# A change to a kernel

A Trainium2 kernel in raw Bass. Each change is traced through the code before it is run; then its result is given, and at the end why.

## The inputs

From the reference program:

~~~python
kernel_name = 'mk_conv_preact_d2_conv_nhwc192_r2_d35baf'
~~~

The reference program's inputs, by name, type and shape:

~~~text
x: float32 [2, 128, 128, 96]
L0_conv_w_qkv: float32 [1, 1, 96, 288]
L0_conv_b_qkv: float32 [288]
L0_conv_w_dw: float32 [3, 3, 1, 288]
L0_conv_b_dw: float32 [288]
L0_conv_temperature: float32 [1, 4, 1, 1]
L0_conv_w_out: float32 [1, 1, 96, 96]
L0_conv_b_out: float32 [96]
~~~

## The kernel

This version passes the check below. Parts that the changes do not touch are left out, as marked.

~~~python
from contextlib import ExitStack
import concourse.bass as bass
from concourse import mybir
ALU = mybir.AluOpType
ACT = mybir.ActivationFunctionType
X = mybir.AxisListType.X
F32 = mybir.dt.float32
F16 = mybir.dt.float16
BF16 = mybir.dt.bfloat16
I32 = mybir.dt.int32
U32 = mybir.dt.uint32
P = 128
B, H, W, C = 2, 128, 128, 96
HEADS = 4
HC = C // HEADS
CV = C + 1
GN = 32
GC = C // GN
TAPS = [(dy, dx) for dy in range(3) for dx in range(3)]
WSCALE = 1024.0
PLANE = W * C
MG = 16
MC = 8
KK = 9
MR = MC * KK
HM, WM = W - 2, C - 2
ROUND = 1.5 * 2.0 ** 23
BIG = 1.0e30
TWO_ONES = 0x3C003C00
PADW = W + 2
XCR = C + 6
QROWS = 32
NQ = H // QROWS
def by_planes(d):
    return d.rearrange("y (x c) -> x y c", c=C)
class Count:
    def __init__(self, eng, sem):
        self.eng, self.sem, self.n = eng, sem, 0
    def done(self, ins):
        self.n += 1
        ins.then_inc(self.sem, 1)
        return self.n
    def then_wait(self, ins):
        self.eng.wait_ge(self.sem, self.done(ins))
def chunk_stats(nc, img, row, stats, q, groups):
    for g in groups:
        last = nc.vector.bn_stats(stats[:, g, bass.ds(q, 1), :].rearrange("p a s -> p (a s)"),
                                  img[:, bass.ds(row, QROWS), GC * g:GC * g + GC])
    return last
def group_stats_local(nc, c, stats, part, dev):
    parts = stats[:].rearrange("p g q (e s) -> p g (q e) s", s=3)
    m, v = parts[:, :, :, 1], parts[:, :, :, 2]
    c.then_wait(nc.vector.tensor_reduce(part[:, 0, :], m, X, ALU.add))
    nc.vector.tensor_reduce(part[:, 1, :], v, X, ALU.add)
    c.then_wait(nc.vector.tensor_scalar(part[:, 0, :], part[:, 0, :], 0.5 / NQ, None, ALU.mult))
    c.then_wait(nc.vector.tensor_tensor(dev[:], m, part[:, 0, :].unsqueeze(2).to_broadcast([P, GN, 2 * NQ]),
                                        ALU.subtract))
    c.then_wait(nc.vector.tensor_tensor(dev[:], dev[:], dev[:], ALU.mult))
    c.then_wait(nc.vector.tensor_reduce(part[:, 2, :], dev[:], X, ALU.add))
    c.then_wait(nc.vector.scalar_tensor_tensor(part[:, 1, :], part[:, 2, :], float(QROWS * GC // 2),
                                               part[:, 1, :], ALU.mult, ALU.add))
    c.then_wait(nc.vector.tensor_scalar(part[:, 1, :], part[:, 1, :], 1.0 / (H * GC), None, ALU.mult))
def group_stats(nc, dve, c, stats, dev, part, ps, mom, ready, summed, rooted):
    group_stats_local(nc, c, stats, part, dev)
    c.then_wait(nc.vector.tensor_copy(part[:, 3, :], part[:, 0, :]))
    dve.sem_inc(ready, 1)
    dve.wait_ge(summed, 1)
    c.then_wait(nc.vector.tensor_copy(mom[:, 0, :], ps[:, 0, :]))
    c.then_wait(nc.vector.tensor_tensor(part[:, 0, :], part[:, 0, :], mom[:, 0, :], ALU.subtract))
    c.then_wait(nc.vector.tensor_tensor(part[:, 0, :], part[:, 0, :], part[:, 0, :], ALU.mult))
    c.then_wait(nc.vector.tensor_tensor(part[:, 1, :], part[:, 1, :], part[:, 0, :], ALU.add))
    dve.sem_inc(ready, 1)
    dve.wait_ge(rooted, 1)
    c.then_wait(nc.vector.reciprocal(mom[:, 1, :], mom[:, 1, :]))
def group_stats_sums(nc, pe, k, part, ps, ready, summed):
    for step, line in ((0, 3), (1, 1)):
        pe.wait_ge(ready, step + 1)
        nc.tensor.matmul(ps[:, step, :], k["mean_ones"][:, :], part[:, line, :], start=True,
                         stop=True).then_inc(summed, 1)
def group_stats_root(nc, act, k, ps, mom, summed, rooted):
    act.wait_ge(summed, 2)
    nc.scalar.activation(mom[:, 1, :], ps[:, 1, :], ACT.Sqrt, bias=k["eps"][:, 0:1]).then_inc(rooted, 1)
STACKS = 13
def stack_weights(eng, hi, lo, wa, wb, wc, sem):
    def move(dst, src):
        eng.dma_start(dst, src).then_inc(sem, 16)
    by_dx = lambda t, lines, dx: t[lines].rearrange("p (a b) o -> p a b o", b=3)[:, :, dx, :]
    move(wa[0:C], hi[0:C])
    move(wa[C:P], hi[0:32])
    move(wb[0:C], lo[0:C])
    move(wb[C:P], hi[32:64])
    for dx in range(3):
        move(wc[32 * dx:32 * dx + 32], by_dx(hi, slice(64, C), dx))
        move(wc[C + dx:C + dx + 1], by_dx(hi, slice(C, CV), dx))
        move(wc[C + 3 + dx:C + 4 + dx], by_dx(lo, slice(C, CV), dx))
def load_image(eng, x_image, img, loaded, chunks=range(NQ)):
    for q in chunks:
        rows = slice(QROWS * q, QROWS * q + QROWS)
        eng.dma_start(img[:, rows, :], x_image.rearrange("y x c -> x y c")[:, rows, :]).then_inc(loaded[q], 16)
def prepare(nc, k, ins, x, img, img_in):
    with ExitStack() as ctx:
        sb = lambda n, s, d: ctx.enter_context(nc.sbuf_tensor(n, s, d))
        sem = lambda n: ctx.enter_context(nc.semaphore(n))
# ... lines 104 to 111 left out
        ps_wv = ctx.enter_context(nc.psum_tensor("ps_wv", [C, 2, 512], F32))
        weights_in = sem("weights_in")
        zeroed, pooled, made, rounded, turned, dve_own, split, stacked = (
            sem(n) for n in ("pre_zeroed", "pre_pooled", "pre_made", "pre_rounded", "pre_turned", "pre_dve",
                             "pre_split", "pre_stacked"))
        block = ctx.enter_context(nc.Block())
        @block.sync
        def _(sp):
# ... lines 120 to 127 left out
            for h in range(HEADS):
                sp.dma_start(k["temp"][HC * h:HC * h + HC, :],
                             ins["temperature"].rearrange("a h b c -> (a b c) h")[:, h:h + 1]
                             .to_broadcast([HC, 1])).then_inc(weights_in, 16)
            load_image(sp, x[0], img, img_in, range(NQ // 2))
            sp.wait_ge(split, 1)
            stack_weights(sp, wqk_hi, wqk_lo, k["wa"], k["wb"], k["wc"], stacked)
            load_image(sp, x[0], img, img_in, range(NQ // 2, NQ))
            sp.wait_ge(stacked, 16 * STACKS)
        @block.gpsimd
# ... lines 138 to 190 left out
        def _(act):
            act.wait_ge(made, 1)
            nc.scalar.activation(wqk_hi[:], w_full[:, :, 0:2 * C], ACT.Copy, scale=WSCALE).then_inc(rounded, 1)
        @block.tensor
        def _(pe):
            pe.wait_ge(pooled, 1)
            pe.wait_ge(made, 1)
            for t in range(KK):
                last = nc.tensor.transpose(ps_wv[:, t // 5, (t % 5) * CV:(t % 5) * CV + CV],
                                           w_full[:, t, 2 * C:3 * C], k["ident"][0:CV, 0:CV])
            last.then_inc(turned, 1)
ATT_SEMS = ("stat_ready", "stat_summed", "stat_rooted", "a_dve", "padded", "ones_made", "ones_in", "turned",
            "normed", "hi_done", "lo_done", "mom_row", "mom_col", "conv_done", "qk_hi", "qk_lo", "gram_done",
            "gram_out", "att", "att_pe", "att_act", "wf_split", "wf_in", "outs", "evac") \
    + tuple(f"img_in{q}" for q in range(NQ)) + ("rows_ready0", "rows_ready1", "parts_in0", "parts_in1")
def attention(nc, b, k, x, img, x1_dram, x1_out, sems):
    UNITS = H // 4
    PAIRS = H // 2
    MOVES = 6
    with ExitStack() as ctx:
        sb = lambda n, s, d: ctx.enter_context(nc.sbuf_tensor(f"{n}{b}", s, d))
        psum = lambda n, s: ctx.enter_context(nc.psum_tensor(f"{n}{b}", s, F32))
# ... lines 213 to 217 left out
        low = sb("low", [C, 2, 4, PADW], F16)
        part = sb("part", [P, 4, GN], F32)
        mom = sb("mom", [P, 2, GN], F32)
        mom_c = sb("mom_c", [1, 2, C], F32)
        mom_t = sb("mom_t", [C, 2], F32)
# ... lines 223 to 235 left out
        ps_g = [psum(f"ps_g{j}_", [P, 512]) for j in range(2)]
        ps_s = psum("ps_s", [P, 2, GN])
        ps_w = psum("ps_w", [P, 2, 512])
        (stat_ready, stat_summed, stat_rooted, dve_own, padded, ones_made, ones_in, turned, normed, hi_done, lo_done,
         mom_row, mom_col, conv_done, qk_hi, qk_lo, gram_done, gram_out, att, att_pe, att_act, wf_split, wf_in,
         outs, evac) = (
            sems[n] for n in ATT_SEMS[:25])
        img_in = [sems[f"img_in{q}"] for q in range(NQ)]
        rows_ready = [sems[f"rows_ready{j}"] for j in range(2)]
        parts_in = [sems[f"parts_in{j}"] for j in range(2)]
# ... lines 246 to 249 left out
        def _(sp):
            def load_rows(u, s, first=False):
                if not first:
                    sp.wait_ge(turned, u - 1)
                sp.dma_start(rows_in[:, s], xcol[:, bass.ds(u * 4, 4), :]).then_inc(rows_ready[s], 16)
            def spread(u, s):
                sp.wait_ge(lo_done, u + 1)
                rows = bass.ds(u * (4 * PADW) + PADW, 4 * PADW)
                lo = lambda c, d: low[32 * c:32 * c + 32, s].rearrange("p y x -> p (y x)")[:, d:4 * PADW]
                sp.dma_start(flat(xb[0:C])[:, rows], flat(xa[0:C])[:, rows]).then_inc(parts_in[s], 16)
                sp.dma_start(flat(xa[C:P])[:, rows], lo(0, 0)).then_inc(parts_in[s], 16)
                sp.dma_start(flat(xb[C:P])[:, rows], lo(1, 0)).then_inc(parts_in[s], 16)
                for dx in range(3):
                    sp.dma_start(flat(xc[32 * dx:32 * dx + 32])[:, bass.ds(u * (4 * PADW) + PADW, 4 * PADW - dx)],
                                 lo(2, dx)).then_inc(parts_in[s], 16)
# ... lines 265 to 279 left out
            stack_weights(sp, wf_hi, wf_lo, wfa, wfb, wfc, wf_in)
            for q in range(NQ):
                sp.wait_ge(evac, (q + 1) * (QROWS // 4))
                rows = slice(QROWS * q, QROWS * q + QROWS)
                sp.dma_start(by_planes(x1_dram)[:, rows, :], img[:, rows, :]).then_inc(x1_out, 16)
        @block.gpsimd
        def _(pool):
# ... lines 287 to 300 left out
        def _(dve):
            c = Count(dve, dve_own)
            if b == 0:
                for q in range(NQ):
                    dve.wait_ge(img_in[q], 16)
                    last = chunk_stats(nc, img, QROWS * q, k["stats"], q, range(GN))
                c.then_wait(last)
            group_stats(nc, dve, c, k["stats"], k["dev"], part, ps_s, mom, stat_ready, stat_summed, stat_rooted)
            c.then_wait(nc.vector.tensor_copy(mom_c[0:1].rearrange("p m (g j) -> p m g j", j=GC),
                                              mom[0:1].unsqueeze(3).to_broadcast([1, 2, GN, GC])))
            dve.sem_inc(mom_row, 1)
            dve.wait_ge(mom_col, 1)
            c.then_wait(nc.vector.tensor_copy(mom_t[:, :], ps[0][0:C, 0:2]))
            dve.wait_ge(padded, 1)
            def norm(u, s, first=False):
                dve.wait_ge(turned, u + 1)
                if not first:
                    dve.wait_ge(hi_done, u - 1)
                    dve.wait_ge(lo_done, u - 1)
                nc.vector.tensor_scalar(z[:, s, :], ps_w[0:C, s, :], mom_t[:, 0:1], mom_t[:, 1:2], ALU.subtract,
                                        ALU.mult).then_inc(normed, 1)
            def low_part(u, s, first=False):
                dve.wait_ge(hi_done, u + 1)
                if not first:
                    dve.wait_ge(parts_in[s], (u - s) * (8 * MOVES))
                nc.vector.tensor_tensor(low[:, s, :, 1:W + 1], z[:, s, :].rearrange("p (y x) -> p y x", x=W),
                                        xa[0:C, bass.ds(u * 4 + 1, 4), 1:W + 1], ALU.subtract
                                        ).then_inc(lo_done, 1)
            def qk_low(u, s):
                dve.wait_ge(qk_hi, u + 1)
                nc.vector.tensor_tensor(qk[:, s, :, 2 * C:4 * C],
                                        ps[s][:, 0:4 * C].rearrange("p (r o) -> p r o", r=2),
                                        qk[:, s, :, 0:2 * C], ALU.subtract).then_inc(qk_lo, 1)
# ... lines 334 to 377 left out
            def add_rows(u, s):
                dve.wait_ge(outs, u + 1)
                rows = img[:, bass.ds(u * 4, 4), :]
                nc.vector.scalar_tensor_tensor(rows, ps[s][:, 0:4 * C].rearrange("p (y c) -> p y c", c=C),
                                               1.0 / WSCALE, rows, ALU.mult, ALU.add).then_inc(evac, 1)
            if b > 0:
                for q in range(NQ):
                    dve.wait_ge(img_in[q], 16)
            PER = QROWS // 4
            for j in range(PER):
                add_rows(j, j % 2)
            with dve.Fori(1, NQ) as q:
                dve.wait_ge(evac, q * PER)
                for j in range(PER):
                    add_rows(q * PER + j, j % 2)
                    chunk_stats(nc, img, q * QROWS - QROWS, k["stats"], q - 1,
                                range(GN // PER * j, GN // PER * (j + 1)))
            dve.wait_ge(evac, UNITS)
            c.then_wait(chunk_stats(nc, img, H - QROWS, k["stats"], NQ - 1, range(GN)))
        @block.scalar
        def _(act):
            group_stats_root(nc, act, k, ps_s, mom, stat_summed, stat_rooted)
            act.wait_ge(padded, 1)
            def high(u, s):
                act.wait_ge(normed, u + 1)
                nc.scalar.activation(xa[0:C, bass.ds(u * 4 + 1, 4), 1:W + 1],
                                     z[:, s, :].rearrange("p (y x) -> p y x", x=W), ACT.Copy).then_inc(hi_done, 1)
            def qk_high(u, s, first=False):
                act.wait_ge(conv_done, u + 1)
                if not first:
                    act.wait_ge(gram_done, u - 1)
                nc.scalar.activation(qk[:, s, :, 0:2 * C], ps[s][:, 0:4 * C].rearrange("p (r o) -> p r o", r=2),
                                     ACT.Copy).then_inc(qk_hi, 1)
# ... lines 411 to 440 left out
        def _(pe):
            group_stats_sums(nc, pe, k, part, ps_s, stat_ready, stat_summed)
            pe.wait_ge(mom_row, 1)
            for j in range(2):
# ... lines 445 to 447 left out
            def turn(u, s, first=False):
                pe.wait_ge(rows_ready[s], (u - s) * 8 + 16)
                if not first:
                    pe.wait_ge(normed, u - 1)
                for r in range(4):
                    last = nc.tensor.transpose(ps_w[0:C, s, r * W:r * W + W], rows_in[:, s, r, :], k["ident"][:, :])
                last.then_inc(turned, 1)
            def conv(bank, y, rows, wa, wb, wc, n, sem_):
                for r in range(rows):
                    out = bank[:, r * n:r * n + n]
                    for t, (dy, dx) in enumerate(TAPS):
                        row = y + r + dy
                        nc.tensor.matmul(out, xa[:, row, dx:dx + W], wa[:, t, :], start=(t == 0), stop=False)
                        nc.tensor.matmul(out, xb[:, row, dx:dx + W], wb[:, t, :], start=False, stop=False)
                    for dy in range(3):
                        last = nc.tensor.matmul(out, xc[:, y + r + dy, 0:W], wc[:, dy, :],
                                                start=False, stop=(dy == 2))
                last.then_inc(sem_, 1)
            def conv_qk(u, s, first=False):
                if not first:
                    pe.wait_ge(qk_lo, u - 1)
                conv(ps[s], u * 2, 2, k["wa"], k["wb"], k["wc"], 2 * C, conv_done)
            def grams(u, s):
                pe.wait_ge(qk_lo, u + 1)
                for r in range(2):
                    q = lambda j: qk[:, s, r, j * C:j * C + C]
                    mm = lambda out, a, c_: nc.tensor.matmul(out, a, c_, start=False, stop=False,
                                                             skip_group_check=True)
                    mm(ps_g[0][0:C, 0:4 * C], q(1), qk[:, s, r, :])
                    mm(ps_g[1][0:C, 0:C], q(3), q(0))
                    last = mm(ps_g[1][0:C, C:3 * C], q(0),
                              qk[:, s, r, :].rearrange("p (a o) -> p a o", a=2)[:, :, 0:C])
                last.then_inc(gram_done, 1)
            def rows_spread(u, s):
                pe.wait_ge(parts_in[s], (u - s) * (8 * MOVES) + 16 * MOVES)
# ... lines 483 to 527 left out
            def conv_out(u, s, first=False):
                if not first:
                    pe.wait_ge(evac, u - 1)
                conv(ps[s], u * 4, 4, wfa, wfb, wfc, C, outs)
# ... lines 532 to 536 left out
def motif_grams(nc, b, k, img, f_dram, x1_out, pick_dram, att_sems):
    with ExitStack() as ctx:
        sb = lambda n, s, d: ctx.enter_context(nc.sbuf_tensor(f"{n}{b}", s, d))
        psum = lambda n, s: ctx.enter_context(nc.psum_tensor(f"{n}{b}", s, F32))
        sem = lambda n: ctx.enter_context(nc.semaphore(f"{n}{b}"))
        f = sb("f", [P, H, C], F32)
        stage = [sb(f"stage{s}_", [P, 3, MC, C], F32) for s in range(2)]
        patches = [sb(f"patches{s}_", [P, 2, C * 3 * MC], F16) for s in range(2)]
        part = sb("m_part", [P, 4, GN], F32)
        mom = sb("m_mom", [P, 2, GN], F32)
        half = sb("half", [MR, 2, MR], F32)
        g_half = sb("g_half", [MR, MG, MR], F32)
# ... lines 549 to 560 left out
        ps_t = [psum(f"ps_gt{j}_", [P, 512]) for j in range(3)]
        ps_s = psum("ps_gs", [P, 2, GN])
        (ready, summed, rooted, own, sub_done, f_done, hi_done, lo_done, f_out, main_done, half_done,
         a_done, post_pe, post_act, picks, pick_pe, pick_out) = (
            sem(n) for n in ("m_ready", "m_summed", "m_rooted", "m_dve", "m_sub", "m_f", "m_hi", "m_lo",
                             "f_out", "main_done", "half_done", "a_done", "post_pe", "post_act", "picks", "pick_pe",
                             "pick_out"))
        stage_in = [sem(f"stage_in{s}_") for s in range(2)]
        PER = 6
        Q = 4
# ... lines 571 to 577 left out
            def load(g, s, first=False):
                if not first:
                    sp.wait_ge(lo_done, g - 1)
                for ki in range(3):
                    sp.dma_start(stage[s][0:HM, ki], f[ki:ki + HM, bass.ds(g * MC, MC), :]
                                 ).then_inc(stage_in[s], 16)
# ... lines 584 to 599 left out
        def _(pool):
            for q in range(1, Q):
                r = slice(32 * q, 32 * q + 32)
                pool.wait_ge(sub_done, q + 1)
                if q == 1:
                    pool.wait_ge(f_done, 1)
                fg = f[:, r, :].rearrange("p y (g j) -> p y g j", j=GC)
                nc.gpsimd.tensor_tensor(fg, fg, mom[:, 1, :].unsqueeze(1).unsqueeze(3)
                                        .to_broadcast([P, 32, GN, GC]), ALU.mult).then_inc(f_done, 1)
        @block.scalar
        def _(act):
            group_stats_root(nc, act, k, ps_s, mom, summed, rooted)
            def high(i, s, first):
                act.wait_ge(stage_in[s], i * 48 + 48)
                if not first:
                    act.wait_ge(main_done, i * 2 + (s - 1))
                nc.scalar.activation(by_shift(patches[s], 0), stage[s][0:HM], ACT.Copy).then_inc(hi_done, 1)
            def halve(i, s, first):
                act.wait_ge(main_done, i * 2 + (s + 1))
                if not first:
                    act.wait_ge(a_done, i * 2 + (s - 1))
                nc.scalar.activation(half[:, s, :], ps_a[s][0:MR, 0:MR], ACT.Copy, scale=0.5).then_inc(half_done, 1)
            def store(q):
                act.wait_ge(f_done, q + 1)
                r = slice(32 * q, 32 * q + 32)
                act.dma_start(by_planes(f_dram)[:, r, :], f[:, r, :]).then_inc(f_out, 16)
# ... lines 626 to 639 left out
            for step, dst in enumerate((g_turn, g_all)):
                for j in range(3):
                    n = min(PER, MG - PER * j)
                    act.wait_ge(post_pe, 3 * step + j + 1)
                    nc.scalar.activation(dst[:, PER * j:PER * j + n, :],
                                         ps_t[j][0:MR, 0:n * MR].rearrange("p (g r) -> p g r", r=MR),
                                         ACT.Copy).then_inc(post_act, 1)
        @block.tensor
        def _(pe):
            group_stats_sums(nc, pe, k, part, ps_s, ready, summed)
            def grams(i, s, first):
                pe.wait_ge(lo_done, i * 2 + (s + 1))
                if not first:
                    pe.wait_ge(a_done, i * 2 + (s - 1))
                for w in range(WM):
                    cols = slice(3 * MC * w, 3 * MC * w + MR)
                    last = nc.tensor.matmul(ps_a[s][0:MR, 0:2 * MR], patches[s][0:HM, 0, cols],
                                            patches[s][0:HM, :, cols], start=(w == 0), stop=(w == WM - 1))
                last.then_inc(main_done, 1)
# ... lines 659 to 664 left out
            for g in range(MG):
                last = nc.tensor.matmul(ps_t[g // PER][0:MR, (g % PER) * MR:(g % PER) * MR + MR], g_half[:, g, :],
                                        k["order"][:, :], start=True, stop=True)
                if g % PER == PER - 1 or g == MG - 1:
                    last.then_inc(post_pe, 1)
            for g in range(MG):
                if g % PER == 0:
                    pe.wait_ge(post_act, g // PER + 1)
                out = ps_t[g // PER][0:MR, (g % PER) * MR:(g % PER) * MR + MR]
                nc.tensor.matmul(out, g_turn[:, g, :], k["order"][:, :], start=True, stop=False)
                last = nc.tensor.matmul(out, k["order"][:, :], g_turn[:, g, :], start=False, stop=True)
                if g % PER == PER - 1 or g == MG - 1:
                    last.then_inc(post_pe, 1)
            pe.wait_ge(pick_pe, 1)
# ... lines 679 to 683 left out
        def _(dve):
            c = Count(dve, own)
            group_stats(nc, dve, c, k["stats"], k["dev"], part, ps_s, mom, ready, summed, rooted)
            moment = lambda m: mom[:, m, :].unsqueeze(1).unsqueeze(3).to_broadcast([P, 32, GN, GC])
            for q in range(Q):
                r = slice(32 * q, 32 * q + 32)
# ... lines 690 to 694 left out
                    nc.vector.tensor_tensor(fg, fg, moment(1), ALU.mult).then_inc(f_done, 1)
            def low(i, s):
                dve.wait_ge(hi_done, i * 2 + (s + 1))
                nc.vector.tensor_tensor(by_shift(patches[s], 1), stage[s][0:HM], by_shift(patches[s], 0),
                                        ALU.subtract).then_inc(lo_done, 1)
            def half_gram(i, s):
                dve.wait_ge(half_done, i * 2 + (s + 1))
                nc.vector.tensor_tensor(g_half[:, bass.ds(i * 2 + s, 1), :],
                                        ps_a[s][0:MR, MR:2 * MR].unsqueeze(1), half[:, s, :].unsqueeze(1),
                                        ALU.add).then_inc(a_done, 1)
            low(0, 0)
            low(0, 1)
            with dve.Fori(0, MG // 2 - 1) as i:
                for s in range(2):
                    half_gram(i, s)
                    low(i + 1, s)
            for s in range(2):
                half_gram(MG // 2 - 1, s)
            dve.wait_ge(post_act, 6)
            c.then_wait(nc.vector.tensor_tensor(g_all[:], g_all[:], k["same_block"][:, :].unsqueeze(1)
                                                .to_broadcast([MR, MG, MR]), ALU.mult))
            c.then_wait(nc.vector.tensor_reduce(blk[:], g_all[:].rearrange("p g (j d) -> p g d j", d=MC), X,
                                                ALU.add))
            own8 = k["own"][:, :].unsqueeze(1).to_broadcast([MR, MG, MC])
            iota8 = k["iota"][0:MR, 0:MC].unsqueeze(1).to_broadcast([MR, MG, MC])
            c.then_wait(nc.vector.tensor_tensor(tmp[:], blk[:], own8, ALU.mult))
            c.then_wait(nc.vector.tensor_reduce(sqc[:, :], tmp[:], X, ALU.add))
            dve.sem_inc(pick_pe, 1)
            dve.wait_ge(post_pe, 7)
            c.then_wait(nc.vector.tensor_tensor(d2[:], ps_a[0][0:MR, 0:MG * MC].rearrange("p (g d) -> p g d", d=MC),
                                                sqc[:, :].unsqueeze(2).to_broadcast([MR, MG, MC]), ALU.add))
            c.then_wait(nc.vector.scalar_tensor_tensor(d2[:], blk[:], -2.0, d2[:], ALU.mult, ALU.add))
            c.then_wait(nc.vector.tensor_scalar(tmp[:], own8, BIG, None, ALU.mult))
            c.then_wait(nc.vector.tensor_tensor(d2[:], d2[:], tmp[:], ALU.add))
            c.then_wait(nc.vector.tensor_reduce(mn[:, :], d2[:], X, ALU.min))
            c.then_wait(nc.vector.tensor_tensor(d2[:], d2[:], mn[:, :].unsqueeze(2).to_broadcast([MR, MG, MC]),
                                                ALU.is_equal))
            c.then_wait(nc.vector.tensor_scalar(tmp[:], iota8, -float(MC), None, ALU.add))
            c.then_wait(nc.vector.tensor_tensor(tmp[:], tmp[:], d2[:], ALU.mult))
            c.then_wait(nc.vector.tensor_reduce(mn[:, :], tmp[:], X, ALU.min))
            c.then_wait(nc.vector.tensor_scalar(mn[:, :], mn[:, :], float(MC), None, ALU.add))
            dve.sem_inc(pick_pe, 1)
            dve.wait_ge(post_pe, 8)
            c.then_wait(nc.vector.tensor_copy(nnt[:, :], ps_a[1][0:MG, 0:MR]))
            u, ge, cu, ku, kui, t1, t2, cm = (sel[:, j, :] for j in range(8))
            jj = k["iota"][0:MG, 0:KK]
            c.then_wait(nc.vector.tensor_reduce(u, nnt[:, :].rearrange("p (j d) -> p j d", d=MC), X, ALU.max))
            c.then_wait(nc.vector.tensor_tensor(eq2[:, :].rearrange("p (j d) -> p j d", d=MC),
                                                nnt[:, :].rearrange("p (j d) -> p j d", d=MC),
                                                u.unsqueeze(2).to_broadcast([MG, KK, MC]), ALU.is_equal))
            c.then_wait(nc.vector.tensor_reduce(cm, eq2[:, :].rearrange("p (j d) -> p j d", d=MC), X, ALU.add))
            c.then_wait(nc.vector.tensor_tensor(t1, u, jj, ALU.subtract))
            c.then_wait(nc.vector.tensor_scalar(ge, t1, 0.0, None, ALU.is_ge))
            c.then_wait(nc.vector.tensor_scalar(t1, t1, float(KK), None, ALU.add))
            c.then_wait(nc.vector.scalar_tensor_tensor(ku, ge, -float(KK), t1, ALU.mult, ALU.add))
            c.then_wait(nc.vector.scalar_tensor_tensor(cu, ge, -1.0, jj, ALU.add, ALU.add))
            c.then_wait(nc.vector.tensor_scalar(t1, ku, 3.0, None, ALU.is_ge))
            c.then_wait(nc.vector.tensor_scalar(t2, ku, 6.0, None, ALU.is_ge))
            c.then_wait(nc.vector.tensor_tensor(kui, t1, t2, ALU.add))
            c.then_wait(nc.vector.scalar_tensor_tensor(t1, kui, float(C - 3), ku, ALU.mult, ALU.add))
            c.then_wait(nc.vector.scalar_tensor_tensor(t2, cu, float(PLANE), t1, ALU.mult, ALU.add))
            c.then_wait(nc.vector.tensor_scalar(offs[:, :], t2, k["group_base"][0:MG, :], None,
                                                ALU.add))
            dve.sem_inc(picks, 1)
            c.then_wait(nc.vector.tensor_scalar(cm, cm, 1.0 / MC, None, ALU.mult))
            dve.sem_inc(picks, 1)
def motif_terms(nc, b, k, x, f_dram, x1_dram, pick_dram, out):
    R = 16
    N = H // R
    SLOTS = 4
    NR = R + 2
    BR = 4
    PRODS, RNDS = 4, 3
    with ExitStack() as ctx:
        sb = lambda n, s, d: ctx.enter_context(nc.sbuf_tensor(f"{n}{b}", s, d))
        sem = lambda n: ctx.enter_context(nc.semaphore(f"{n}{b}"))
        near = sb("near", [P, SLOTS, NR * C], F32)
        near2 = sb("near2", [P, SLOTS, NR * C], F32)
        fc = sb("fc", [P, SLOTS, R * C], F32)
        x1c = sb("x1c", [P, SLOTS, R * C], F32)
        prod = sb("prod", [P, PRODS, R, WM], F32)
        rnd_m = sb("rnd_m", [P, 2, R, WM], F32)
        rnd = sb("rnd", [P, RNDS, R, WM], F32)
        over = sb("over", [P, 2, R, WM], BF16)
        if b + 1 < B:
            x_next = sb("x_next", [P, QROWS, C], F32)
            next_in, next_stats = sem("next_in"), sem("next_stats")
        pick = sb("pick", [P, 4], F32)
        scale = sb("scale", [P, KK], F32)
        index_f = sb("index_f", [P, 2, N], F32)
        index = sb("index", [P, 2, N], I32)
        acc = [ctx.enter_context(nc.psum_tensor(f"acc{s}_{b}", [P, R // BR, 512], F32)) for s in range(2)]
        (pick_in, own, scaled, indexed, edged, prod_v, prod_p, rm_done, rnd_done, over_done, acc_done, out_ready,
         fold) = (
            sem(n) for n in ("pick_in", "t_dve", "scaled", "indexed", "edged", "prod_v", "prod_p", "rm_done",
                             "rnd_done", "over_done", "acc_done", "out_ready", "fold"))
        stored, near_in, near2_in, fc_in, x1_in = ([sem(f"{n}{j}_") for j in range(SLOTS)]
                                                   for n in ("stored", "near_in", "near2_in", "fc_in", "x1_in"))
        moved = [sem(f"moved{s}_") for s in range(2)]
        steps = [(2 * m + s, sh) for m in range(N // 2) for sh in range(KK) for s in range(2)]
        number = {st: n for n, st in enumerate(steps)}
        on_pool = [sh in (1, 4, 7) for i, sh in steps]
        PER, LOAD_AT, STATS_AT = len(steps) // NQ, 5, 9
        after = {i: number[(i, KK - 1)] + 1 for i in range(N)}
        first_row = lambda i: max(R * i - 2, 0)
        last_row = lambda i: min(R * i + R - 1, HM - 1)
        def product_made(eng, n):
            eng.wait_ge(prod_p if on_pool[n] else prod_v, sum(p == on_pool[n] for p in on_pool[:n + 1]))
        def product_inputs(eng, n):
            i, sh = steps[n]
            s = i % SLOTS
            if sh == 0:
                eng.wait_ge(near_in[s], 16 * (i // SLOTS + 1))
                eng.wait_ge(fc_in[s], 16 * (i // SLOTS + 1))
                eng.wait_ge(edged, 2 if i == N - 1 else 1)
            else:
                eng.wait_ge(moved[i % 2], 16 * (8 * (i // 2) + sh))
            if n >= PRODS:
                eng.wait_ge(over_done, n - PRODS + 1)
        def product(vec, n):
            i, sh = steps[n]
            s, (dy, dx) = i % SLOTS, TAPS[sh]
            fv = fc[:, s, :].rearrange("p (r c) -> p r c", c=C)[:, :, dx:dx + WM]
            nv = near[:, s, :].rearrange("p (r c) -> p r c", c=C)[:, 2 - dy:2 - dy + R, 0:WM]
            return vec.tensor_tensor(prod[:, n % PRODS], fv, nv, ALU.mult)
        def run(i):
            a = (first_row(i) - (R * i - 2)) * C
            return slice(a, a + (last_row(i) - first_row(i)) * C + WM)
        out_p = out[b].rearrange("y x c -> y (x c)")
        block = ctx.enter_context(nc.Block())
        @block.sync
        def _(sp):
            def load_rows(dst, src, i, sem_):
                sp.dma_start(dst[:, i % SLOTS, :], src[:, R * i * C:(R * i + R) * C]).then_inc(sem_[i % SLOTS], 16)
            for j in range(2):
                for half_ in range(2):
                    sp.dma_start(pick[:, 2 * j + half_:2 * j + half_ + 1],
                                 pick_dram[b, j, half_].rearrange("g (c o) -> (g c) o", o=1)
                                 ).then_inc(pick_in, 16)
            def load_next(q):
                sp.dma_start(x_next[:], x[b + 1].rearrange("y x c -> x y c")[:, QROWS * q:QROWS * (q + 1), :]
                             ).then_inc(next_in, 16)
            def store(i):
                sp.wait_ge(out_ready, i + 1)
                sp.dma_start(out_p[:, R * i * C:(R * i + R) * C], x1c[:, i % SLOTS, :]
                             ).then_inc(stored[i % SLOTS], 16)
            for i in range(2):
                load_rows(fc, f_dram, i, fc_in)
            for n, (i, sh) in enumerate(steps):
                if sh >= 1:
                    if sh == 1:
                        sp.wait_ge(near2_in[i % SLOTS], 16 * (i // SLOTS + 1))
                    product_made(sp, n - 2)
                    sp.dma_start(near[MC - sh:P:MC, i % SLOTS, run(i)], near2[MC - sh:P:MC, i % SLOTS, run(i)]
                                 ).then_inc(moved[i % 2], 16)
                if sh == 1 and i + 2 < N:
                    if i >= 2:
                        product_made(sp, number[(i - 2, KK - 1)])
                        product_made(sp, number[(i - 2, KK - 2)])
                        if b == 1:
                            sp.wait_ge(fold, i - 1)
                    load_rows(fc, f_dram, i + 2, fc_in)
                if i >= 2 and sh == 2:
                    store(i - 2)
                if sh == 2 and i < 2:
                    load_rows(x1c, x1_dram, i, x1_in)
                if b + 1 < B and n % PER == LOAD_AT:
                    if n >= PER:
                        sp.wait_ge(next_stats, n // PER)
                    load_next(n // PER)
                if sh == 5 and i + 2 < N:
                    if i >= 2:
                        sp.wait_ge(stored[(i + 2) % SLOTS], 16 * ((i + 2) // SLOTS))
                    load_rows(x1c, x1_dram, i + 2, x1_in)
            for i in range(N - 2, N):
                store(i)
            for j in range(SLOTS):
                sp.wait_ge(stored[j], 16 * (N // SLOTS))
        @block.gpsimd
        def _(pool):
            def gather(i, second):
                s = i % SLOTS
                pool.indirect_dma_start(
                    (near2 if second else near)[:, s, run(i)], None, f_dram.rearrange("y (e o) -> (y e) o", o=1),
                    bass.IndirectOffsetOnAxis(ap=index[:, second, i:i + 1], axis=0)
                ).then_inc((near2_in if second else near_in)[s], 16)
            nc.gpsimd.memset(near[:, 0, 0:2 * C], 0.0).then_inc(edged, 1)
            pool.wait_ge(indexed, 1)
            for second in range(2):
                gather(0, second)
                gather(1, second)
            for n, (i, sh) in enumerate(steps):
                if sh == 2 and i + 2 < N:
                    if i >= 2:
                        product_made(pool, number[(i - 2, KK - 1)])
                        product_made(pool, number[(i - 2, KK - 2)])
                    if i + 2 == N - 1:
                        nc.gpsimd.memset(near[:, (i + 2) % SLOTS, R * C:NR * C], 0.0).then_inc(edged, 1)
                    gather(i + 2, 0)
                    gather(i + 2, 1)
                if on_pool[n]:
                    product_inputs(pool, n)
                    product(nc.gpsimd, n).then_inc(prod_p, 1)
        @block.vector
        def _(dve):
            c = Count(dve, own)
            dve.wait_ge(pick_in, 64)
            for i in range(N):
                last = nc.vector.tensor_scalar(index_f[:, :, i], pick[:, 0:2], float(first_row(i) * C), None,
                                               ALU.add)
            c.then_wait(last)
            nc.vector.tensor_copy(index[:], index_f[:]).then_inc(indexed, 1)
            nc.vector.tensor_scalar(scale[:, :], k["second_block"][:, :], pick[:, 3:4], None, ALU.mult)
            c.then_wait(nc.vector.tensor_scalar(k["first_part"][:, :], k["second_block"][:, :], -1.0, 1.0, ALU.mult,
                                                ALU.add))
            nc.vector.scalar_tensor_tensor(scale[:, :], k["first_part"][:, :], pick[:, 2:3], scale[:, :],
                                           ALU.mult, ALU.add).then_inc(scaled, 1)
            dve.wait_ge(scaled, 1)
            def overshoot(n):
                sh = steps[n][1]
                dve.wait_ge(rnd_done, n + 1)
                if n >= 2:
                    dve.wait_ge(acc_done, n - 1)
                nc.vector.scalar_tensor_tensor(over[:, n % 2], prod[:, n % PRODS], scale[:, sh:sh + 1],
                                               rnd[:, n % RNDS], ALU.mult, ALU.is_lt).then_inc(over_done, 1)
            def finish(i):
                dve.wait_ge(acc_done, after[i])
                dve.wait_ge(x1_in[i % SLOTS], 16 * (i // SLOTS + 1))
                if b == 1:
                    dve.wait_ge(fold, i + 1)
                v = x1c[:, i % SLOTS, :].rearrange("p (m c) -> p m c", c=BR * C)
                nc.vector.tensor_tensor(v, v, acc[i % 2][:, :, 0:BR * C], ALU.add).then_inc(out_ready, 1)
            def own_patches(i):
                s = i % SLOTS
                dve.wait_ge(fc_in[s], 16 * (i // SLOTS + 1))
                dve.wait_ge(x1_in[s], 16 * (i // SLOTS + 1))
                fv = fc[:, s, :].rearrange("p (r c) -> p r c", c=C)
                xv = x1c[:, s, :].rearrange("p (r c) -> p r c", c=C)
                top, end = (2 if i == 0 else 0), (R - 2 if i == N - 1 else R)
                rows = [(slice(top, end), 3.0)]
                rows += [(slice(r, r + 1), r + 1.0) for r in range(top)]
                rows += [(slice(r, r + 1), float(R - r)) for r in range(end, R)]
                for r, in_rows in rows:
                    for cols, in_cols in ((slice(2, C - 2), 3.0), (slice(0, C, C - 1), 1.0),
                                          (slice(1, C - 1, C - 3), 2.0)):
                        last = nc.vector.scalar_tensor_tensor(xv[:, r, cols], fv[:, r, cols], in_rows * in_cols,
                                                              xv[:, r, cols], ALU.mult, ALU.add)
                last.then_inc(fold, 1)
            def stats_share(n):
                q = n // PER
                part, parts = n % PER - STATS_AT, PER - STATS_AT
                if part == 0:
                    dve.wait_ge(next_in, 16 * (q + 1))
                if part >= 0:
                    groups = range(GN * part // parts, GN * (part + 1) // parts)
                    last = chunk_stats(nc, x_next, 0, k["stats"], q, groups)
                    if groups[-1] == GN - 1:
                        last.then_inc(next_stats, 1)
            LAG = 2
            for n in range(len(steps) + LAG):
                if n < len(steps) and not on_pool[n]:
                    product_inputs(dve, n)
                    product(nc.vector, n).then_inc(prod_v, 1)
                if n >= LAG:
                    overshoot(n - LAG)
                    i, sh = steps[n - LAG]
                    if i >= 2 and sh == 0:
                        finish(i - 2)
                    if b == 1 and sh == 3:
                        own_patches(i)
                if b + 1 < B and n < len(steps):
                    stats_share(n)
            finish(N - 2)
            finish(N - 1)
            if b + 1 < B:
                dve.wait_ge(next_stats, NQ)
        @block.scalar
        def _(act):
            act.wait_ge(scaled, 1)
            for n, (i, sh) in enumerate(steps):
                product_made(act, n)
                if n >= 2:
                    act.wait_ge(rnd_done, n - 1)
                nc.scalar.activation(rnd_m[:, n % 2], prod[:, n % PRODS], ACT.Identity,
                                     bias=k["plus_round"][:, 0:1], scale=scale[:, sh:sh + 1]).then_inc(rm_done, 1)
                act.wait_ge(rm_done, n + 1)
                if n >= RNDS:
                    act.wait_ge(acc_done, n - RNDS + 1)
                nc.scalar.activation(rnd[:, n % RNDS], rnd_m[:, n % 2], ACT.Identity,
                                     bias=k["minus_round"][:, 0:1]).then_inc(rnd_done, 1)
        @block.tensor
        def _(pe):
            for n, (i, sh) in enumerate(steps):
                dx = TAPS[sh][1]
                bank = acc[i % 2]
                if sh == 0:
                    if i >= 2:
                        pe.wait_ge(out_ready, i - 1)
                    for m in range(R // BR):
                        nc.tensor.matmul(bank[:, m, 0:BR * C], k["zeros"][:, 0:P], k["zeros"][:, 0:BR * C],
                                         start=True, stop=False, skip_group_check=True)
                o = lambda m: bank[:, m, 0:BR * C].rearrange("p (r c) -> p r c", c=C)[:, :, dx:dx + WM]
                pe.wait_ge(rnd_done, n + 1)
                for m in range(R // BR):
                    nc.tensor.matmul(o(m), k["ident"][:, :], rnd[:, n % RNDS, BR * m:BR * m + BR, :], start=False,
                                     stop=False, skip_group_check=True)
                pe.wait_ge(over_done, n + 1)
                for m in range(R // BR):
                    last = nc.tensor.matmul(o(m), k["minus_ident"][:, :], over[:, n % 2, BR * m:BR * m + BR, :],
                                            start=False, stop=(sh == KK - 1), skip_group_check=True)
                last.then_inc(acc_done, 1)
def build(nc, x, w_qkv, b_qkv, w_dw, b_dw, temperature, w_out, b_out, out):
    f_dram = [nc.dram_tensor(f"f_planes{b}", (H, PLANE), F32).ap() for b in range(B)]
    x1_dram = [nc.dram_tensor(f"x1_planes{b}", (H, PLANE), F32).ap() for b in range(B)]
    pick_dram = nc.dram_tensor("picks_dram", (B, 2, 2, MG, MC), F32).ap()
    ins = dict(w_qkv=w_qkv, b_qkv=b_qkv, w_dw=w_dw, b_dw=b_dw, temperature=temperature, w_out=w_out, b_out=b_out)
    with ExitStack() as ctx:
        sb = lambda n, s, d: ctx.enter_context(nc.sbuf_tensor(n, s, d))
        k = dict(
            ident=sb("ident", [P, P], F32), minus_ident=sb("minus_ident", [P, P], BF16),
            zeros=sb("zeros_k", [P, 4 * C], BF16), mean_ones=sb("mean_ones", [P, P], F32),
            eps=sb("eps", [P, 1], F32), plus_round=sb("plus_round", [P, 1], F32),
            minus_round=sb("minus_round", [P, 1], F32),
            same_head=sb("same_head", [C, C], F32), same_block=sb("same_block", [MR, MR], F32),
            order=sb("order", [MR, MR], F32), own=sb("own8", [MR, MC], F32), iota=sb("iota", [P, 32], F32),
            group_base=sb("group_base", [P, 1], F32), plane_f=sb("plane_f", [P, 1], F32),
            second_block=sb("second_block", [P, KK], F32), first_part=sb("first_part", [P, KK], F32),
            temp=sb("temp", [C, 1], F32), w_out=sb("w_out_s", [C, C], F32), b_out=sb("b_out_s", [CV, C], F32),
            wa=sb("wa", [P, KK, 2 * C], F16), wb=sb("wb", [P, KK, 2 * C], F16), wc=sb("wc", [XCR, 3, 2 * C], F16),
            stats=sb("stats", [P, GN, NQ, 6], F32), dev=sb("dev", [P, GN, 2 * NQ], F32),
            wv_t=sb("wv_t", [C, KK, CV], F32),
        )
        x1_out = [ctx.enter_context(nc.semaphore(f"x1_out{b}")) for b in range(B)]
        att_sems = {n: ctx.enter_context(nc.semaphore(n)) for n in ATT_SEMS}
        for b in range(B):
            with nc.sbuf_tensor(f"img{b}", [P, H, C], F32) as img:
                if b == 0:
                    prepare(nc, k, ins, x, img, [att_sems[f"img_in{q}"] for q in range(NQ)])
                attention(nc, b, k, x, img, x1_dram[b], x1_out[b], att_sems)
                motif_grams(nc, b, k, img, f_dram[b], x1_out[b], pick_dram, att_sems)
            motif_terms(nc, b, k, x, f_dram[b], x1_dram[b], pick_dram, out)
_INS = ["x", "L0_conv_w_qkv", "L0_conv_b_qkv", "L0_conv_w_dw", "L0_conv_b_dw", "L0_conv_temperature",
        "L0_conv_w_out", "L0_conv_b_out"]
def kernel(**inputs):
# ... lines 1039 to 1044 left out
    for name in _INS:
        a = np.ascontiguousarray(inputs[name])
        arrays[f"in_{name}"] = a
        args.append(nc.dram_tensor(f"in_{name}", a.shape, my.dt.from_np(a.dtype), kind="ExternalInput").ap())
    out = nc.dram_tensor("out_0", (B, H, W, C), F32, kind="ExternalOutput").ap()
# ... lines 1050 to 1053 left out
~~~

## The check

Each version is built for the chip and then run in the instruction-level simulator with its race detector on. The run must end, and the outputs must be finite and agree with the reference within bounds. A version can fail by a data race, a semaphore race, a deadlock, NaN or inf, wrong values, a read of memory that it has not written, or a refusal by the build. The simulator fills memory that was never written with NaN and refuses most reads of bytes that still belong to an earlier tile. The race detector takes semaphore waits and drains, with what follows from them, as order. Queue order serves between TensorE's matmuls and transposes, except in the row-tile case below; on another engine it does not order a compute instruction's write after an earlier compute instruction's read, whatever the distance. It also counts as data races, when nothing orders them, two engines on one PSUM bank and 32-partition quadrant, reads included; two matmuls from different row tiles of one tiling mode into one bank and quadrant; and two Pool instructions in which different Q7 cores both read or both write the same 16 partitions, the cores being counted from each operand's start partition. A wait on an engine's compute instruction covers its earlier compute instructions. Most reads of SBUF or PSUM bytes last written under another tensor's name are refused, padding included.

## Change 1, to the kernel above

~~~diff
--- before.py
+++ after.py
@@ -777,8 +777,9 @@
         rnd = sb("rnd", [P, RNDS, R, WM], F32)
         over = sb("over", [P, 2, R, WM], BF16)
         if b + 1 < B:
-            x_next = sb("x_next", [P, QROWS, C], F32)
-            next_in, next_stats = sem("next_in"), sem("next_stats")
+            x_next = sb("x_next", [P, 2 * QROWS, C], F32)
+            next_in = [sem(f"next_in{j}_") for j in range(2)]
+            next_stats = sem("next_stats")
         pick = sb("pick", [P, 4], F32)
         scale = sb("scale", [P, KK], F32)
         index_f = sb("index_f", [P, 2, N], F32)
@@ -794,7 +795,7 @@
         steps = [(2 * m + s, sh) for m in range(N // 2) for sh in range(KK) for s in range(2)]
         number = {st: n for n, st in enumerate(steps)}
         on_pool = [sh in (1, 4, 7) for i, sh in steps]
-        PER, LOAD_AT, STATS_AT = len(steps) // NQ, 5, 9
+        STATS_PER, STATS_AT, LOAD_AT = 13, 19, 6
         after = {i: number[(i, KK - 1)] + 1 for i in range(N)}
         first_row = lambda i: max(R * i - 2, 0)
         last_row = lambda i: min(R * i + R - 1, HM - 1)
@@ -831,9 +832,14 @@
                     sp.dma_start(pick[:, 2 * j + half_:2 * j + half_ + 1],
                                  pick_dram[b, j, half_].rearrange("g (c o) -> (g c) o", o=1)
                                  ).then_inc(pick_in, 16)
-            def load_next(q):
-                sp.dma_start(x_next[:], x[b + 1].rearrange("y x c -> x y c")[:, QROWS * q:QROWS * (q + 1), :]
-                             ).then_inc(next_in, 16)
+            def load_next(q, piece):
+                rows, slot = QROWS // 4, QROWS * (q % 2)
+                if q >= 2 and piece == 0:
+                    sp.wait_ge(next_stats, q - 1)
+                sp.dma_start(x_next[:, slot + rows * piece:slot + rows * (piece + 1), :],
+                             x[b + 1].rearrange("y x c -> x y c")[:, QROWS * q + rows * piece:
+                                                                  QROWS * q + rows * (piece + 1), :]
+                             ).then_inc(next_in[q % 2], 16)
             def store(i):
                 sp.wait_ge(out_ready, i + 1)
                 sp.dma_start(out_p[:, R * i * C:(R * i + R) * C], x1c[:, i % SLOTS, :]
@@ -847,21 +853,20 @@
                     product_made(sp, n - 2)
                     sp.dma_start(near[MC - sh:P:MC, i % SLOTS, run(i)], near2[MC - sh:P:MC, i % SLOTS, run(i)]
                                  ).then_inc(moved[i % 2], 16)
-                if sh == 1 and i + 2 < N:
+                if sh == 3 and i + 2 < N:
                     if i >= 2:
                         product_made(sp, number[(i - 2, KK - 1)])
                         product_made(sp, number[(i - 2, KK - 2)])
                         if b == 1:
                             sp.wait_ge(fold, i - 1)
                     load_rows(fc, f_dram, i + 2, fc_in)
-                if i >= 2 and sh == 2:
+                if i >= 2 and sh == 1:
                     store(i - 2)
-                if sh == 2 and i < 2:
+                if sh == 1 and i < 2:
                     load_rows(x1c, x1_dram, i, x1_in)
-                if b + 1 < B and n % PER == LOAD_AT:
-                    if n >= PER:
-                        sp.wait_ge(next_stats, n // PER)
-                    load_next(n // PER)
+                q, part = (n - LOAD_AT) // STATS_PER, (n - LOAD_AT) % STATS_PER
+                if b + 1 < B and 0 <= q < NQ and part in (0, 3, 6, 9):
+                    load_next(q, part // 3)
                 if sh == 5 and i + 2 < N:
                     if i >= 2:
                         sp.wait_ge(stored[(i + 2) % SLOTS], 16 * ((i + 2) // SLOTS))
@@ -884,14 +889,13 @@
                 gather(0, second)
                 gather(1, second)
             for n, (i, sh) in enumerate(steps):
-                if sh == 2 and i + 2 < N:
-                    if i >= 2:
+                if sh in (2, 4) and i + 2 < N:
+                    if sh == 2 and i >= 2:
                         product_made(pool, number[(i - 2, KK - 1)])
                         product_made(pool, number[(i - 2, KK - 2)])
-                    if i + 2 == N - 1:
+                    if sh == 2 and i + 2 == N - 1:
                         nc.gpsimd.memset(near[:, (i + 2) % SLOTS, R * C:NR * C], 0.0).then_inc(edged, 1)
-                    gather(i + 2, 0)
-                    gather(i + 2, 1)
+                    gather(i + 2, sh // 2 - 1)
                 if on_pool[n]:
                     product_inputs(pool, n)
                     product(nc.gpsimd, n).then_inc(prod_p, 1)
@@ -941,14 +945,13 @@
                                                               xv[:, r, cols], ALU.mult, ALU.add)
                 last.then_inc(fold, 1)
             def stats_share(n):
-                q = n // PER
-                part, parts = n % PER - STATS_AT, PER - STATS_AT
-                if part == 0:
-                    dve.wait_ge(next_in, 16 * (q + 1))
-                if part >= 0:
-                    groups = range(GN * part // parts, GN * (part + 1) // parts)
-                    last = chunk_stats(nc, x_next, 0, k["stats"], q, groups)
-                    if groups[-1] == GN - 1:
+                q, part = (n - STATS_AT) // STATS_PER, (n - STATS_AT) % STATS_PER
+                if 0 <= q < NQ:
+                    if part == 0:
+                        dve.wait_ge(next_in[q % 2], 64 * (q // 2 + 1))
+                    groups = range(GN * part // STATS_PER, GN * (part + 1) // STATS_PER)
+                    last = chunk_stats(nc, x_next, QROWS * (q % 2), k["stats"], q, groups)
+                    if part == STATS_PER - 1:
                         last.then_inc(next_stats, 1)
             LAG = 2
             for n in range(len(steps) + LAG):
~~~

### Trace

1. Hunks in order.
- `x_next` grows to `[P, 64, C]`; `next_in` becomes two semaphores, `next_stats` stays one.
- `PER` gives way to `STATS_PER, STATS_AT, LOAD_AT = 13, 19, 6`.
- `load_next(q, piece)` loads 8 rows into half `q % 2`, raising `next_in[q % 2]`.
- The SP loop moves the `fc` load from sh 1 to sh 3, `store(i - 2)` and the first `x1c` loads from sh 2 to sh 1, and retimes `load_next`.
- Pool issues the `near2` gather at sh 4, the `near` gather still at sh 2.
- `stats_share` spreads each chunk over 13 steps.

2. Does SBUF still hold? In `motif_terms` for b=0, per partition: near 4·18·96·4 = 27648, near2 27648, fc 24576, x1c 24576, prod 4·16·94·4 = 24064, rnd_m 12032, rnd 18048, over 6016, x_next 64·96·4 = 24576. That is 189184. The small ones are pick 16, scale 36, index_f 64, index 64, giving 189364. The constants in `k`: ident 512, minus_ident 256, zeros 768, mean_ones 512 (2048); eps and the two rounds 12; same_head 384; same_block and order 576; own 32; iota 128; group_base and plane_f 8; second_block and first_part 72; temp 4; w_out and b_out 768; wa and wb 6912; wc 1152; stats 3072; dev 1024; wv_t 3492. Sum 19684. The total is 209048. Padding small tensors to 32 bytes adds about 300, about 209350. The Trainium skill's page "SBUF — State Buffer" puts the usable room at 224 − 16, about 208 KiB. About 3.5 KB remains. `img` is released before `motif_terms`, by the end of its `with`. Tight, but it fits.

3. Are the loads complete and distinct? `len(steps)` = 4·9·2 = 72. For n < 6, q is −1 and is excluded. Parts 0, 3, 6, 9 give pieces 0 to 3:
- q=0 at n = 6, 9, 12, 15 into rows 0..31;
- q=1 at n = 19, 22, 25, 28 into rows 32..63;
- q=2 at n = 32, 35, 38, 41 into rows 0..31;
- q=3 at n = 45, 48, 51, 54 into rows 32..63.
The source rows are `QROWS * q + rows * piece`, the last being 96+24..128. Destination and source are both [128, 8, 96].

4. Can a wait on `next_in` be met by partial increments of other DMAs? DVE waits at n=19 for `next_in[0]` ≥ 64, at 32 for `next_in[1]` ≥ 64, at 45 for `next_in[0]` ≥ 128, at 58 for `next_in[1]` ≥ 128. Each value needs all the DMAs issued so far on that semaphore. The q=2 pieces follow `sp.wait_ge(next_stats, 1)`, raised only after DVE passed 64, and q=3 follows `next_stats` ≥ 2. No later DMA can fill an earlier count.

5. Are overwrites of a half ordered after its reads? `next_stats` rises on the last `bn_stats` when `part == STATS_PER - 1`: n = 31, 44, 57, 70. A wait on it covers earlier DVE reads. Piece 0 waits and pieces 1 to 3 sit behind it on the SP queue. Groups: part 0 gives range(0,2), part 6 range(14,17), part 12 range(29,32). Consecutive ranges meet, so all 32 groups are covered and none is empty. n=71 gives q=4, excluded. The final `dve.wait_ge(next_stats, NQ)` sees 4.

6. Could SP and DVE block each other over these waits? At n=32 SP needs DVE iteration 31. That iteration makes product 31 (i=3, sh 6), which needs the `moved` DMA SP issued at 31, and `overshoot(29)`. At n=45 SP needs iteration 44, whose product is on Pool; DVE has product 43 (sh 3) before it, fed by SP at 43. In the other direction DVE's waits at 19, 32, 45, 58 need SP through 15, 28, 41, 54. No cycle.

7. Does the earlier `store(i - 2)` deadlock? For i=2m, SP stands at n=18m+2 on `out_ready` ≥ i−1. DVE calls `finish(i-2)` in iteration 18m+2, after `overshoot(18m)`; sh 1 is on Pool, so that iteration has no DVE product. It needs `rnd_done` 18m+1 and `acc_done` ≥ after[i−2] = 18(m−1)+17 = 18m−1. Products 18m and 18m+1 need gathers and `fc` loads issued in the previous pair. PE step 18m−2 has its inputs. With m=1, SP is at 20 and DVE also needs `next_in[0]` 64 at 19, issued by 15. With m=3, SP is at 56 and DVE needs the wait at 45, issued by 41. For the odd image block i=2m+1, SP waits at 18m+3; DVE iteration 18m+3 needs `overshoot(18m+1)`, with `acc_done` ≥ 18m; step 18m−1 satisfies it. The `moved` DMA for that same n was already issued above the store. It resolves without SP going further.

8. Is `x1c` still protected? The sh 5 load still waits `stored[(i + 2) % SLOTS]`: i=2, slot 0, value 16, and `store(0)` is issued at (2,1), earlier still. For i=0 and 1 the loads at n=2 and 3 write fresh slots; `finish` and `own_patches` wait `x1_in`. Closed.

9. The `fc` load at (i,3) overwrites slot (i+2)%4, last read by block i−2. It keeps both `product_made` waits, sh 8 on DVE and sh 7 on Pool, and for b=1 `fold` ≥ i−1, which `own_patches(i-2)` has given. Its reader is product (i+2, 0), waiting `fc_in`; for i=0 the load is at n=6 and the reader at n=18. Pool's later products reach it through `moved`, whose SP issue followed `product_made(sp, n - 2)`. Ordered.

10. Does the split gather lose a wait? At sh 4 the guard `sh == 2 and i >= 2` skips the waits, but Pool's own queue has already passed them at sh 2 of the same i. Product (i−2, 8) had waited `moved` at its 8th DMA, so every read of `near2` in that slot has landed. `sh // 2 - 1` gives 0 then 1, hence near then near2, once each. Memset runs only at (5,2); its bytes 1536..1727 lie past `run(7)`, which ends at 15·96+94 = 1534. SP waits `near2_in` at (i+2,1), after Pool's (i,4). `near2_in[s]` has one gather in flight per slot. No gap appears.

11. Operands: `chunk_stats` reads a [128, 32, 3] view at row 0 or 32 of `x_next`, as legal for VectorE as before. For b=1 `x_next` does not exist, and both callers are guarded by `b + 1 < B`. `PER` has no remaining user in `motif_terms`. One semaphore more leaves the live count below the 256 on the core, of which some are reserved, in the printed code.

12. Forecast. No ordering fault emerges. The riskiest new access is the reuse of an `x_next` half, closed by `sp.wait_ge(next_stats, q - 1)`; the second is `store` at sh 1, closed by `finish` depending only on earlier SP work. The residual doubt is space, about 3.5 KB clear. The version should pass.

Verdict before the run: it passes the check (chance of passing: 86 in 100).

### Result

The version passed the check.

## Why change 1 passed

A near version deadlocked:

~~~text
DeadlockException: Deadlock detected!
simulate(): machine quiescent with 42 timeline(s) still parked — deadlock:
  core 0 I-10350: parked on SemWait { wait: SyncWait { sync_type: semaphore, id: 175, ant_name: Some("over_done0"), wait_mode: sem_ge_imm, wait_value: Some(57), wait_reg: None }, receive_overhead_ns: 29 }
  core 0 I-8604: parked on SemWait { wait: SyncWait { sync_type: semaphore, id: 171, ant_name: Some("prod_v0"), wait_mode: sem_ge_imm, wait_value: Some(39), wait_reg: None }, receive_overhead_ns: 0 }
[cut]
~~~

From that version to this one:

~~~diff
--- before.py
+++ after.py
@@ -796,5 +796,5 @@
         number = {st: n for n, st in enumerate(steps)}
         on_pool = [sh in (1, 4, 7) for i, sh in steps]
-        STATS_AT, STATS_PER = 18, 13
+        STATS_PER, STATS_AT, LOAD_AT = 13, 19, 6
         after = {i: number[(i, KK - 1)] + 1 for i in range(N)}
         first_row = lambda i: max(R * i - 2, 0)
@@ -865,6 +865,7 @@
                 if sh == 1 and i < 2:
                     load_rows(x1c, x1_dram, i, x1_in)
-                if b + 1 < B and n % 4 == 3 and n // 4 < 4 * NQ:
-                    load_next(n // 16, n // 4 % 4)
+                q, part = (n - LOAD_AT) // STATS_PER, (n - LOAD_AT) % STATS_PER
+                if b + 1 < B and 0 <= q < NQ and part in (0, 3, 6, 9):
+                    load_next(q, part // 3)
                 if sh == 5 and i + 2 < N:
                     if i >= 2:
~~~

The tightest place is each chunk's `next_in` wait on DVE: SP must be able to issue all four pieces without DVE going further. In every step with sh ≥ 1, SP runs `product_made(sp, n - 2)` before a piece at n; in a step with sh 0 it does not.

In the passing version the new `part in (0, 3, 6, 9)` line, with `LOAD_AT` 6, issues last pieces at n = 15, 28, 41, 54. DVE waits at 19, 32, 45, 58. SP at 54 (sh 0) waits on no product; its last product wait before that, at 53, is on product 51.

The near version loads at `n % 4 == 3`, so chunk q ends at 16q + 15: 15, 31, 47, 63. Its stats, with `STATS_AT` 18 and 13 steps per chunk, wait at 18, 31, 44, 57. Chunk 2 still gets through, since products 44 and 45 are Pool's. For chunk 3 DVE parks in iteration 57. SP then stops at n = 60 on product 58, which DVE makes in iteration 58, so the piece at 63 never goes out.

The printed message fits. Product 58 is the 39th on DVE (three pairs of 12, then 54, 55, 58), hence `prod_v0` 39. The parked instruction is likely SP's wait or ScalarE's at step 58. `over_done0` 57 is `overshoot(56)`, also due in iteration 58, and likely TensorE's wait at step 56. DVE's own wait lies in the cut part. The rule comes from the code: queues run in program order.

On a chip. No chip run of this version is shown, and a pass in the simulator leaves that open.

The trace in hindsight. The forecast was right. Step 6 decided it: "DVE's waits at 19, 32, 45, 58 need SP through 15, 28, 41, 54" recounts exactly, though it ends at "No cycle" without writing out that SP's last product wait before the piece at 54 is on product 51. Step 12 ranked the reuse of an `x_next` half and the store as riskiest; the near run shows that the load schedule against the stats wait was the fragile point. One detail is false: step 10 calls 1536..1727 bytes, but these are fp32 element offsets, like the 1534 they are compared with; its conclusion stands. The pass settles the space doubt of step 2 (209048 bytes before padding) and the order of `store(i - 2)` in step 7.

To carry over. When a prefetch is cut into pieces placed by loop step and a consumer waits for all of them, compare for every chunk, the last above all, the step of the last piece with the consumer's wait step. Then check that the issuing queue's waits before that piece need nothing the consumer does after its wait.
